# A change to a kernel

A Trainium2 kernel in raw Bass. Each change is traced through the code before it is run; then its result is given, and at the end why.

## The inputs

From the reference program:

~~~python
kernel_name = 'mk_metaformer_d1_conv_nchw256_r2_1e14a9'
~~~

The reference program's inputs, by name, type and shape:

~~~text
x: float32 [32, 128, 56, 56]
L0_conv_w: float32 [128, 128, 3, 3]
L0_conv_b: float32 [128]
L0_conv_gamma: float32 [128]
L0_conv_beta: float32 [128]
L0_ffn_attention_mask: float32 [8, 1, 1, 2048]
L0_ffn_wr: float32 [128, 1]
L0_ffn_br: float32 [1]
L0_ffn_w1: float32 [128, 512]
L0_ffn_b1: float32 [512]
L0_ffn_w2: float32 [512, 128]
L0_ffn_b2: float32 [128]
~~~

## The kernel

This version passes the check below. Parts that the changes do not touch are left out, as marked.

~~~python
import numpy as np
import concourse.bass as bass
from concourse import mybir
from contextlib import ExitStack
C = 128
SIDE = 56
TOK = SIDE * SIDE
ROWS = 8
T = ROWS * SIDE
NCH = TOK // T
TAPS = 9
PAD = SIDE + 2
TILE = 112
NT = TOK // TILE
TPG = T // TILE
HID = 512
NB = HID // C
TOP = max(1, int(0.5 * TOK)) - 1
HALF = (NCH + 1) // 2
CAND = 16
SUB = C // CAND
SLEN = TOK // SUB
# ... lines 23 to 28 stand in the diff
    t = np.zeros((C, K_END), np.float32)
    p, q = np.arange(C)[:, None], np.arange(C)[None, :]
    t[:, K_ID:K_ID + C] = p == q
    t[:, K_CEN:K_CEN + C] = (p == q) - 1.0 / C
    t[:, K_CAND:K_CAND + CAND - 1] = p % CAND == q[:, 1:CAND]
    t[:, K_STRI:K_STRI + C] = p < q
    t[:, K_TRIU:K_TRIU + MR_COLS] = p <= q[:, :MR_COLS]
    t[:, K_ONES:K_ONES + C] = 1.0
    t[:, K_CIDX] = np.arange(C) % CAND
    t[:, K_MHALF:K_END] = -0.5
    return t
POS = 2 * NB * NCH
# ... lines 41 to 45 left out
BASE_AT = [34, 42, 52, 58, 65, 73, 79]
ROUTER_AT = [15, 16, 17, 20, 21, 23, 27]
COUNT_AT = [35, 39, 42, 46, 50, 53, 58, 61]
# ... lines 49 to 57 stand in the diff
    bf16, f16, i32 = mybir.dt.bfloat16, mybir.dt.float16, mybir.dt.int32
    ALU = mybir.AluOpType
    ACT = mybir.ActivationFunctionType
    AX = mybir.AxisListType
    x_v = x_in.rearrange("b c h w -> (b c) (h w)")
    out_v = out.rearrange("b c h w -> (b c) (h w)")
    y_dram = nc.dram_tensor("y_int", [n_img * C, TOK], f16).ap()
    w_dram = nc.dram_tensor("w_row", [n_img, TOK], f32).ap()
    with ExitStack() as ctx:
        def sb(name, shape, dt):
            return ctx.enter_context(nc.sbuf_tensor(name, shape, dt))
        def sem(name):
            return ctx.enter_context(nc.semaphore(name))
# ... lines 71 to 89 stand in the diff
        steps = sb("steps", [C, ROUNDS], f32)
        candc = sb("candc", [C, ROUNDS], f32)
        neg_b = sb("neg_b", [C, 1], f32)
        cand0 = sb("cand0", [C, 1], f32)
        alpha = sb("alpha", [C, 1], f32)
        bn_s = sb("bn_s", [C, 1], f32)
        bn_t = sb("bn_t", [C, 1], f32)
        xb = [sb(f"xb{b}", [C, TOK], f32) for b in range(2)]
# ... lines 98 to 131 stand in the diff
        cnt_c = sb("cnt_c", [C, 1], f16)
        cand_sel = sb("cand_sel", [C, CAND - 1], f16)
        reached = sb("reached", [C, CAND - 1], f32)
        ps = ctx.enter_context(nc.psum_tensor("ps", [C, 8, 512], f32))
        H_BANK, Y_BANK, T_BANK, BC0, BC1 = 0, 4, 5, 6, 7
        CEN_BANK, CONV_BANK = 0, 2
        ties_sb = mk[:, 2, :]
        cnt_ps = ps[:, T_BANK, 0:CAND - 1]
        off_ps = ps[0:MR_ROWS, T_BANK, T:T + 1]
        cw_loaded = sem("cw_loaded")
        kt_loaded = sem("kt_loaded")
        x0_begun = sem("x0_begun")
# ... lines 144 to 151 stand in the diff
        abs_summed = sem("abs_summed")
        cw_signed = sem("cw_signed")
        cw_transposed = sem("cw_transposed")
# ... lines 155 to 175 left out
        var_ready = sem("var_ready")
# ... lines 177 to 180 left out
        rms_ready = sem("rms_ready")
        norm_rows_in = sem("norm_rows_in")
        bc_stats = sem("bc_stats")
        u_ready = sem("u_ready")
        t_ready = sem("t_ready")
        base_ready = sem("base_ready")
# ... lines 187 to 189 left out
        w_taken = sem("w_taken")
# ... lines 191 to 195 left out
        search_step = sem("search_step")
# ... lines 197 to 199 left out
        ties_copied = sem("ties_copied")
        ties_scanned = sem("ties_scanned")
        gate_ready = sem("gate_ready")
# ... lines 203 to 211 stand in the diff
        out_ready = sem("out_ready")
        out_saved = [sem(f"out_saved{b}") for b in range(2)]
        def wait_count(eng, semaphore, value):
            if not (isinstance(value, int) and value <= 0):
                eng.wait_ge(semaphore, value)
        def pairs(eng, body, first, last, lo, hi):
            for n in range(lo, first):
                body(n, n % 2)
            turns = (last - first) // 2
            with eng.Fori(0, turns) as k:
                body(k * 2 + first, first % 2)
                body(k * 2 + (first + 1), (first + 1) % 2)
            for n in range(first + 2 * turns, hi):
                body(n, n % 2)
        def is_int(n):
            return isinstance(n, int)
        def has(n, low=0, high=n_img):
            return not is_int(n) or low <= n < high
        def cut(t, c, size=T):
            return t[:, c * size:(c + 1) * size]
        LOW_PART_AT = [p + 1 for p in NORM_AT]
        def due(table, shift, n, b, pos):
            steps = [table] if is_int(table) else table
            found = []
            for at, m, mb in ((pos, n + shift, (b + shift) % 2), (pos + POS, n + shift - 1, (b + shift + 1) % 2)):
                if at in steps and has(m):
                    found.append((m, mb, steps.index(at)))
            return found
        def done(table, shift, n, pos):
            steps = [table] if is_int(table) else table
# ... lines 242 to 260 stand in the diff
        block = ctx.enter_context(nc.Block())
        @block.sync
        def _(sp):
            sp.dma_start(cw, cw_in.rearrange("o i h w -> o (i h w)")).then_inc(cw_loaded, 16)
            sp.dma_start(xb[0][:, 0:HALF * T], x_v[0:C, 0:HALF * T]).then_inc(x0_begun, 16)
# ... lines 266 to 272 stand in the diff
            sp.dma_start(br_c, br_in.rearrange("(a n) -> a n", a=1).to_broadcast([C, 1])).then_inc(params_in, 16)
            for j in range(NB):
                sp.dma_start(b1c[:, j:j + 1], b1_in[j * C:(j + 1) * C].rearrange("(c a) -> c a", a=1)
                             ).then_inc(params_in, 16)
            def load_x(n, b, part):
                sp.dma_start(xb[b][:, PART[part]], x_v[bass.ds(n * C, C), PART[part]]).then_inc(xy_in[b][part], 16)
            def load_y(n, b, part):
                sp.dma_start(y16[b][:, PART[part]], y_dram[bass.ds(n * C, C), PART[part]]
                             ).then_inc(xy_in[b][part], 16)
            def phase1(n, b):
                sp.wait_ge(split_ready, (n + 1) * NCH)
                if has(n + 2):
                    sp.dma_start(xb[b][:, :], x_v[bass.ds((n + 2) * C, C), :]).then_inc(x_in_s[b], 16)
                else:
                    for part in range(2):
                        load_x(n + 2 - n_img, b, part)
                sp.wait_ge(y_copied, (n + 1) * NCH)
                sp.dma_start(y_dram[bass.ds(n * C, C), :], y16[b][:, :]).then_inc(y_saved[b], 16)
            pairs(sp, phase1, 1, n_img - 2, 0, n_img)
            for b in range(2):
                sp.wait_ge(y_saved[b], 16 * (n_img // 2))
                sp.wait_ge(bn_taken, (n_img - 1 + b) * NCH)
                for part in range(2):
                    load_y(b, b, part)
            def store(n, b, part):
                sp.wait_ge(out_ready, n * NCH + (HALF, NCH)[part])
                sp.dma_start(out_v[bass.ds(n * C, C), PART[part]], yo[b][:, PART[part]]).then_inc(out_saved[b], 16)
            def phase2(n, b):
                if has(n + 2, 2):
                    sp.wait_ge(base_ready, n * NCH + HALF)
                    load_x(n + 2, b, 0)
# ... lines 304 to 320 stand in the diff
                                 wrow[:, :]).then_inc(w_saved, 16)
                    sp.wait_ge(w_saved, (n + 1) * 16)
                    w_n = w_dram[bass.ds(n, 1), :]
                    sp.dma_start(wse[:, :], w_n.rearrange("a (s t) -> s a t", s=SUB).to_broadcast([SUB, CAND, SLEN])
                                 ).then_inc(w_search_in, 16)
                    sp.dma_start(wk[:, :], w_n.rearrange("a (r t) -> (a r) t", t=MR_COLS)).then_inc(w_mask_in, 16)
                if has(n + 2, 2):
                    sp.wait_ge(base_ready, (n + 1) * NCH)
                    load_x(n + 2, b, 1)
                    load_y(n + 2, b, 1)
                if has(n - 1):
                    store(n - 1, 1 - b, 0)
                    store(n - 1, 1 - b, 1)
            pairs(sp, phase2, *P2, -2, n_img + 1)
            for b in range(2):
                sp.wait_ge(out_saved[b], 32 * (n_img // 2))
        @block.gpsimd
# ... lines 338 to 360 stand in the diff
                                                ALU.pow).then_inc(rstd_ready, 1)
                    for m, mb, c in due(RELU_AT, 2, n, b, pos):
                        residual(m, mb, c)
                    for m, mb, c in due(LOW_PART_AT, 1, n, b, pos):
                        if has(m - 1):
# ... lines 366 to 371 stand in the diff
            act.dma_start(kt[:, :], consts).then_inc(kt_loaded, 16)
            act.wait_ge(cw_centred, 1)
            nc.scalar.activation(cwa, cwc, ACT.Abs, accum_out=abs_sum).then_inc(abs_summed, 1)
            nc.scalar.activation(cws, cwc.rearrange("o (i t) -> o t i", t=TAPS),
                                 ACT.Sign).then_inc(cw_signed, 1)
            for t in range(TAPS):
                act.wait_ge(cw_transposed, t + 1)
                nc.scalar.activation(cwT[:, t, :], ps[:, t % 2, 0:C // 2].bitcast(bf16),
                                     ACT.Copy).then_inc(cw_ready, 1)
            def sign(n, b, c):
# ... lines 382 to 388 left out
                bank = CEN_BANK + (b + c) % 2
# ... lines 390 to 394 left out
            def phase1(n, b):
                for c in range(NCH):
                    act.wait_ge(conv_done, n * NCH + c + 1)
                    if c == 0 and has(n - 2):
                        act.wait_ge(y_saved[b], (n - b) * 8)
                        act.wait_ge(bn_taken, (n - 1) * NCH)
                    nc.scalar.activation(cut(y16[b], c), ps[:, CONV_BANK + (b + c) % 2, 0:T],
                                         ACT.Copy).then_inc(y_copied, 1)
                    if has(n + 1):
                        sign(n + 1, 1 - b, c)
            pairs(act, phase1, 3, n_img - 1, 0, n_img)
            act.wait_ge(coef_ready, 2)
            def phase2(n, b):
                for pos in range(POS):
                    slot, j = divmod(pos, 2 * NB)
                    if j < NB and has(n):
                        g = n * NCH + slot
# ... lines 412 to 425 stand in the diff
                        act.wait_ge(y_done, m * NCH + c + 1)
                        if c == 0 and has(m - 2):
                            act.wait_ge(out_saved[mb], (m - mb) * 16)
                        nc.scalar.activation(cut(yo[mb], c), ps[:, Y_BANK, 0:T], ACT.Identity,
                                             bias=b2_c).then_inc(y_taken, 1)
                    for m, mb, c in due(RELU_AT, 2, n, b, pos):
# ... lines 432 to 434 left out
                        nc.scalar.activation(zr[(mb + c) % 2][:, :], cut(y16[mb], c), ACT.Relu,
                                             bias=bn_t[:, :], scale=bn_s[:, :]).then_inc(relu_ready, 1)
                    for m, mb, c in due(LOW_PART_AT, 1, n, b, pos):
                        if has(m - 1):
                            act.wait_ge(h_done, ((m - 1) * NCH + c + 1) * NB)
                            act.wait_ge(w_done, m)
                        act.wait_ge(t_ready, m * NCH + c + 1)
                        nc.scalar.activation(cut(th, c), tr[(mb + c) % 2][:, :], ACT.Copy).then_inc(th_ready, 1)
            pairs(act, phase2, *P2, -2, n_img + 1)
        @block.vector
        def _(dve):
            done = [0]
            def link(ins):
                done[0] += 1
                ins.then_inc(prep, 1)
                dve.wait_ge(prep, done[0])
# ... lines 451 to 453 left out
            V.tensor_copy(centre_r[:, :], kt[:, K_CEN:K_CEN + C]).then_inc(tables_ready, 1)
            def split(n, b, c):
# ... lines 456 to 462 left out
                V.tensor_copy(xh[(b + c) % 2][:, :], cut(xb[b], c)).then_inc(xh_ready, 1)
            def split_low(n, b, c):
                dve.wait_ge(xh_ready, n * NCH + c + 1)
                V.tensor_tensor(xl[(b + c) % 2][:, :], cut(xb[b], c), xh[(b + c) % 2][:, :].bitcast(f32),
                                ALU.subtract).then_inc(split_ready, 1)
# ... lines 468 to 472 left out
            for t in range(TAPS):
                last = V.tensor_scalar(cwc3[:, :, t], cw3[:, :, t], wmean[:, t:t + 1], -1.0, ALU.subtract, ALU.max)
# ... lines 475 to 479 left out
            def batch_stats(n, b, c):
                g = n * NCH + c
                dve.wait_ge(y_copied, g + 1)
                V.bn_stats(bnst[:, bass.ds(g, 1), :], cut(y16[b], c)).then_inc(bn_taken, 1)
            def phase1(n, b):
                for c in range(NCH):
                    if has(n + 1):
                        split(n + 1, 1 - b, c)
                        split_low(n + 1, 1 - b, c)
                    if c:
                        batch_stats(n, b, c - 1)
                    elif has(n - 1):
# ... lines 492 to 509 stand in the diff
            dve.wait_ge(abs_summed, 1)
            link(V.tensor_scalar(alpha[:, :], abs_sum, 1.0 / (C * TAPS), None, ALU.mult))
            link(V.scalar_tensor_tensor(mean_y, bn_mv[:, 0:1], alpha[:, :], cb_c, ALU.mult, ALU.add))
            link(V.tensor_scalar(bn_ve, bn_mv[:, 1:2], alpha[:, :], alpha[:, :], ALU.mult, ALU.mult))
            V.tensor_scalar(bn_ve, bn_ve, EPS, None, ALU.add).then_inc(var_bn_ready, 1)
            link(V.tensor_tensor(bias_d, cb_c, mean_y, ALU.subtract))
            dve.wait_ge(bn_rooted, 1)
# ... lines 517 to 540 stand in the diff
                dve.wait_ge(stat_step, m * STAT_STEPS + j)
            def token_variance(m):
                dve.wait_ge(stats_taken, (m + 1) * NCH)
                V.tensor_tensor(mean2, st[:, :, 1], st[:, :, 4], ALU.add)
                link_stat(V.tensor_tensor(dif, st[:, :, 1], st[:, :, 4], ALU.subtract), m, 1)
# ... lines 546 to 552 stand in the diff
            def split_stats(m):
# ... lines 554 to 561 stand in the diff
                dve.wait_ge(bc_stats, 2 * g + 1)
                V.tensor_tensor(ur[ring][:, :], cut(xb[b], c), ps[:, BC0, 0:T], ALU.mult).then_inc(u_ready, 1)
            def centre_tokens(m, b, c):
                g = m * NCH + c
                ring = (b + c) % 2
                dve.wait_ge(bc_stats, 2 * g + 2)
                dve.wait_ge(u_ready, g + 1)
                wait_count(dve, th_ready, g - 1)
                wait_count(dve, tl_ready, g - 1)
                V.tensor_tensor(tr[ring][:, :], ur[ring][:, :], ps[:, BC1, 0:T], ALU.subtract).then_inc(t_ready, 1)
            def token_base(m, b, c):
# ... lines 573 to 585 stand in the diff
                    dve.wait_ge(w_search_in, (n + 1) * 16)
                else:
                    dve.wait_ge(search_step, n * SEARCH_STEPS + 3 * r)
                with nc.allow_low_precision(reason="integers up to SLEN"):
                    V.tensor_scalar(junk[:, :], wse[:, :], cand0[:, :] if r == 0 else cand_c, None, ALU.is_ge,
                                    ALU.add, accum_out=cnt_c[:, :]).then_inc(part_counts, 1)
            def choose(n, r):
                dve.wait_ge(counts_summed, n * ROUNDS + r + 1)
                V.tensor_scalar(reached[:, :], cnt_ps, float(TOP), None, ALU.is_ge, ALU.add,
# ... lines 595 to 606 stand in the diff
                ins.then_inc(mask_step, 1)
                dve.wait_ge(mask_step, n * MASK_STEPS + j)
            def find_ties(n):
                dve.wait_ge(w_mask_in, (n + 1) * 16)
                V.tensor_scalar(at_least, wk[:, :], lo_c[R, :], 0.0, ALU.subtract, ALU.is_ge)
                link_mask(V.tensor_scalar(above, wk[:, :], lo_c[R, :], steps[R, ROUNDS - 1:ROUNDS],
                                          ALU.subtract, ALU.is_ge), n, 1)
                link_mask(V.tensor_tensor(ties, at_least, above, ALU.subtract), n, 2)
                V.tensor_reduce(rowg_c[R, :], above, AX.X, ALU.add)
                V.tensor_reduce(rowe_c[R, :], ties, AX.X, ALU.add).then_inc(ties_ready, 1)
            def copy_ties(n):
                dve.wait_ge(ties_t, n + 1)
                V.tensor_copy(et[:, :], ps[0:MR_COLS, T_BANK, 0:MR_ROWS])
                V.tensor_copy(off_c[R, :], off_ps).then_inc(ties_copied, 1)
            def gates(n):
                dve.wait_ge(ties_scanned, n + 1)
                dve.wait_ge(ties_copied, n + 1)
                link_mask(V.tensor_scalar(keep, ps[R, T_BANK, C:C + MR_COLS], off_c[R, :], float(TOP),
                                          ALU.add, ALU.is_le), n, 3)
                link_mask(V.tensor_tensor(keep, keep, ties, ALU.mult), n, 4)
# ... lines 627 to 643 stand in the diff
                    rounds = due(COUNT_AT, 0, *at)
                    for m, mb, r in rounds:
                        choose(m, r)
                    for m, mb, _ in due(COUNT_AT[0] - 1, 0, *at):
                        count_above(m, 0)
                    for m, mb, _ in due(MASK_AT, 0, *at):
# ... lines 650 to 656 stand in the diff
                        scale_tokens(m, mb, c)
                    for m, mb, r in rounds:
                        raise_end(m, r)
                    for m, mb, c in due([p + 1 for p in NORM_AT], 1, *at):
                        centre_tokens(m, mb, c)
                    for m, mb, _ in due(STAT_AT - 1, 1, *at):
                        mean_over_std(m)
                    for m, mb, c in due(OUT_AT, -1, *at):
# ... lines 665 to 667 left out
                    for m, mb, _ in due(ROUTER_AT[-1] + 1, 0, *at):
                        take_router(m)
                    for m, mb, _ in due(VAR_AT, 1, *at):
# ... lines 671 to 678 stand in the diff
                        if r + 1 < ROUNDS:
                            count_above(m, r + 1)
                        else:
                            find_ties(m)
            pairs(dve, phase2, *P2, -1, n_img + 1)
        @block.tensor
        def _(pe):
            M = nc.tensor.matmul
# ... lines 687 to 693 left out
            def centre(n, b, c):
# ... lines 695 to 697 left out
                bank = ps[:, CEN_BANK + (b + c) % 2, 0:T]
                M(bank, centre_r[:, :], xh[(b + c) % 2][:, :], start=True, stop=False)
                M(bank, centre_r[:, :], xl[(b + c) % 2][:, :], start=False, stop=True).then_inc(centred, 1)
            def conv(n, b, c):
# ... lines 702 to 704 left out
                bank = ps[:, CONV_BANK + (b + c) % 2, 0:T].rearrange("p (r w) -> p r w", w=SIDE)
                for t in range(TAPS):
                    dy, dx = divmod(t, 3)
                    last = M(bank, cwT[:, t, :], sg[b][:, c * ROWS + dy:c * ROWS + dy + ROWS, dx:dx + SIDE],
                             start=t == 0, stop=t == TAPS - 1)
                last.then_inc(conv_done, 1)
            for c in range(NCH):
                centre(0, 0, c)
            def phase1(n, b):
                for c in range(NCH):
# ... lines 715 to 723 stand in the diff
                pe.wait_ge(x1_ready, m * NCH + c + 1)
                wait_count(pe, t_ready if c % 2 else u_ready, done(NORM_AT, 1, n, pos))
                if c % 2:
                    wait_count(pe, gated, done(OUT_AT, -1, n, pos))
                if c > 1:
                    pe.wait_ge(stats_taken, m * NCH + c - 1)
                for i in range(TPG):
                    lo = c * T + i * TILE
                    last = nc.tensor.transpose(ps[0:TILE, BC0 + c % 2, i * C:(i + 1) * C], xb[b][:, lo:lo + TILE], ident)
                last.then_inc(transposed, 1)
            def router(n, b, c):
                pe.wait_ge(tl_ready, n * NCH + c + 1)
                if c == 0 and has(n - 1):
                    pe.wait_ge(mask_step, (n - 1) * MASK_STEPS + 3)
                bank = ps[:, T_BANK, 0:T]
                for i, (w, t) in enumerate(((wsel_h, th), (wsel_h, tl), (wsel_l, th))):
                    last = M(bank, w[:, C - c:2 * C - c], cut(t, c), start=c == 0 and i == 0,
                             stop=c == NCH - 1 and i == 2)
                if c == NCH - 1:
                    last.then_inc(w_done, 1)
            def rows_of_stats(m, n, pos):
                pe.wait_ge(mr_ready, m + 1)
                wait_count(pe, u_ready, done(NORM_AT, 1, n, pos))
                for q in range(2):
                    last = nc.tensor.transpose(ps[0:NT, BC0, q * C:q * C + TILE], rm[:, q, :],
                                               ident[0:TILE, 0:TILE])
                last.then_inc(stat_rows, 1)
# ... lines 751 to 777 stand in the diff
                M(bank, w1_h[:, blk], cut(tl, c), start=False, stop=False)
                M(bank, w1_l[:, blk], cut(th, c), start=False, stop=True).then_inc(h_done, 1)
            def output(n, b, c, j):
                g = n * NCH + c
                if j == 0:
# ... lines 783 to 793 stand in the diff
                pe.wait_ge(part_counts, n * ROUNDS + r + 1)
                if r == 0:
                    pe.wait_ge(w_taken, n + 1)
                M(cnt_ps, cnt_c[:, :].to_broadcast([C, C]), cand_sel[:, :], start=True,
                  stop=True).then_inc(counts_summed, 1)
            def transpose_ties(n):
                pe.wait_ge(ties_ready, n + 1)
                R = slice(0, MR_ROWS)
                nc.tensor.transpose(ps[0:MR_COLS, T_BANK, 0:MR_ROWS], ties_sb, ident[R, R])
                M(off_ps, kt[R, K_ONES:K_ONES + MR_ROWS], rowg_c[R, :], start=True, stop=False)
                M(off_ps, kt[R, K_STRI:K_STRI + MR_ROWS], rowe_c[R, :], start=False, stop=True).then_inc(ties_t, 1)
# ... lines 805 to 808 left out
            def phase2(n, b):
                for pos in range(POS):
# ... lines 811 to 817 left out
                    at = (n, b, pos)
# ... lines 819 to 852 left out
~~~

## The check

Each version is built for the chip and then run in the instruction-level simulator with its race detector on. The run must end, and the outputs must be finite and agree with the reference within bounds. A version can fail by a data race, a semaphore race, a deadlock, NaN or inf, wrong values, a read of memory that it has not written, or a refusal by the build. The simulator fills memory that was never written with NaN and refuses most reads of bytes that still belong to an earlier tile.

## Change 1, to the kernel above

~~~diff
--- before.py
+++ after.py
@@ -23,6 +23,9 @@
 ROUNDS = 8
 MR_ROWS, MR_COLS = 98, 32
 EPS = 1e-5
+PIECES = 3
+T_SCALE = 1024.0
+W_TOP = 2.0 ** 14
 K_ID, K_CEN, K_STRI, K_TRIU, K_ONES, K_CAND, K_CIDX, K_MHALF, K_END = (
     0, 128, 256, 384, 416, 544, 560, 561, 561 + NT)
 def constants():
@@ -49,9 +52,6 @@
 MASK_AT = 66
 SCAN_AT = 69
 OUT_AT = [19, 24, 29, 33, 38, 45, 52]
-LOW_LAG = 4
-POOL_LOW_BLOCKS = ((0, 1, 2, 3), (1,), (2,), (0, 1, 2, 3), (0, 1, 3), (0, 1, 2, 3), (0, 1, 2, 3))
-POOL_LOW = [(c, j) for c, blocks in enumerate(POOL_LOW_BLOCKS) for j in blocks]
 def block_kernel(nc, consts, x_in, cw_in, cb_in, gamma_in, beta_in, wr_in, br_in, w1_in, b1_in,
                  w2_in, b2_in, out, n_img):
     f32, f32r = mybir.dt.float32, mybir.dt.float32r
@@ -71,19 +71,26 @@
         kt = sb("kt", [C, K_END], f32)
         ident = kt[:, K_ID:K_ID + C]
         centre_r = sb("centre_r", [C, C], f32r)
-        ones_r = sb("ones_r", [C, C], f32r)
+        ones_b = sb("ones_b", [C, C], bf16)
         cwT = sb("cwT", [C, TAPS, C], bf16)
-        w1_h = sb("w1_h", [C, HID], f32r)
-        w1_l = sb("w1_l", [C, HID], f32r)
-        w2_h = sb("w2_h", [C, NB, C], f32r)
-        w2_l = sb("w2_l", [C, NB, C], f32r)
+        w1_h = sb("w1_h", [C, HID], f16)
+        w1_l = sb("w1_l", [C, HID], f16)
+        w1_s = sb("w1_s", [C, HID], f32)
+        w2_c = sb("w2_c", [C, NB, C], f32)
         b1c = sb("b1c", [C, NB], f32)
         cols = sb("cols", [C, 8], f32)
         cb_c, gamma_c, beta_c, b2_c, wr_c, br_c = (cols[:, i:i + 1] for i in range(6))
-        wsel_h = sb("wsel_h", [C, 2 * C], f32r)
-        wsel_l = sb("wsel_l", [C, 2 * C], f32r)
+        wsel_h = sb("wsel_h", [C, 2 * C], f16)
+        wsel_l = sb("wsel_l", [C, 2 * C], f16)
+        wr_s = sb("wr_s", [C, 1], f32)
+        norms = sb("norms", [C, 2], f32)
+        roots = sb("roots", [C, 2], f32)
+        up = sb("up", [C, 2], f32)
+        undo = sb("undo", [C, 2], f32)
         sm = sb("sm", [C, 32], f32)
-        (wr2, bound2, bound, half, abs_sum, bn_ve, bn_r, mean_y, bias_d) = (sm[:, i:i + 1] for i in range(9))
+        (bound, abs_sum, bn_ve, bn_r, mean_y, bias_d) = (sm[:, i:i + 1] for i in range(6))
+        half = sm[:, 6:8]
+        squares = sm[:, 8:10]
         wmean = sm[:, 16:16 + TAPS]
         bn_mv = sm[:, 26:28]
         ident_b = sb("ident_b", [C, C], bf16)
@@ -98,34 +105,33 @@
         y16 = [sb(f"y16{b}", [C, TOK], f16) for b in range(2)]
         base = [sb(f"base{b}", [C, TOK], f32) for b in range(2)]
         yo = [sb(f"yo{b}", [C, TOK], f32) for b in range(2)]
-        th = sb("th", [C, TOK], f32r)
-        tl = sb("tl", [C, TOK], f32r)
+        th = sb("th", [C, TOK], f16)
+        tl = sb("tl", [C, TOK], f16)
         sg = [yo[b][:, 0:PAD * PAD // 2].bitcast(bf16).rearrange("p (r w) -> p r w", w=PAD) for b in range(2)]
         bnst = base[0][:, 0:n_img * NCH * 6].rearrange("p (g s) -> p g s", s=6)
-        xh = [th[:, b * T:(b + 1) * T] for b in range(2)]
-        xl = [tl[:, b * T:(b + 1) * T] for b in range(2)]
+        xh = [sb(f"xh{b}", [C, T], f32r) for b in range(2)]
+        xl = [sb(f"xl{b}", [C, T], f32r) for b in range(2)]
         zr = [sb(f"zr{b}", [C, T], f32) for b in range(2)]
         ur = [sb(f"ur{b}", [C, T], f32) for b in range(2)]
         tr = [sb(f"tr{b}", [C, T], f32) for b in range(2)]
-        hs = sb("hs", [C, NB, T], f32)
-        hh = [sb(f"hh{b}", [C, NB, T], f32r) for b in range(2)]
-        hl = [sb(f"hl{b}", [C, NB, T], f32r) for b in range(2)]
+        hs = [sb(f"hs{b}", [C, NB, T], f32) for b in range(2)]
         cw, cwc = (o[:, TOK - C * TAPS:TOK] for o in yo)
         cwa = base[1][:, 0:C * TAPS]
         cws = base[1][:, C * TAPS:C * TAPS * 3 // 2].bitcast(bf16).rearrange("o (t i) -> o t i", i=C)
         w1_f = base[1][:, 2 * C * TAPS:2 * C * TAPS + HID]
-        w2_f = base[0][:, TOK - HID:TOK].rearrange("p (n d) -> p n d", d=C)
-        rows = sb("rows", [C, TOK], f32r)
+        rows = sb("rows", [C, TOK], bf16)
         st = sb("st", [TILE, NT, 6], f32)
         stw = sb("stw", [TILE, 6, NT], f32)
         rm = sb("rm", [TILE, 2, NT], f32)
-        rms = sb("rms", [NT, 2, 2, TILE], f32r)
+        rms = sb("rms", [NT, PIECES, 2, TILE], bf16)
+        rrest = sb("rrest", [NT, 2, TILE], f32)
         wrow = sb("wrow", [NCH, T], f32)
         wse = sb("wse", [C, SLEN], f32)
         junk = sb("junk", [C, SLEN], bf16)
         wk = sb("wk", [MR_ROWS, MR_COLS], f32)
         mk = sb("mk", [MR_ROWS, 8, MR_COLS], f32)
-        mks = sb("mks", [MR_ROWS, 2, MR_COLS], f32r)
+        mks = sb("mks", [MR_ROWS, PIECES, MR_COLS], bf16)
+        grest = sb("grest", [MR_ROWS, MR_COLS], f32)
         et = sb("et", [MR_COLS, MR_ROWS], f32)
         srch = sb("srch", [C, 8], f32)
         lo_c, cand_c, rowg_c, rowe_c, off_c, idx_c = (srch[:, i:i + 1] for i in range(6))
@@ -144,8 +150,8 @@
         params_in = sem("params_in")
         prep = sem("prep")
         prep_pool = sem("prep_pool")
-        wr2_ready = sem("wr2_ready")
-        wr2_summed = sem("wr2_summed")
+        squares_ready = sem("squares_ready")
+        squares_summed = sem("squares_summed")
         bound_ready = sem("bound_ready")
         bound_rooted = sem("bound_rooted")
         cw_centred = sem("cw_centred")
@@ -203,9 +209,7 @@
         gate_rows_in = sem("gate_rows_in")
         bc_gate = sem("bc_gate")
         h_done = sem("h_done")
-        hh_ready = sem("hh_ready")
-        hl_dve = sem("hl_dve")
-        hl_pool = sem("hl_pool")
+        h_ready = sem("h_ready")
         y_done = sem("y_done")
         y_taken = sem("y_taken")
         gated = sem("gated")
@@ -242,19 +246,7 @@
             if is_int(n):
                 return sum((m - shift) * POS + p < n * POS + pos for m in range(n_img) for p in steps)
             return (n + shift) * len(steps) + (sum(p < pos for p in steps) - sum(p - POS >= pos for p in steps))
-        low_blocks = {True: sorted(POOL_LOW),
-                      False: sorted({(c, j) for c in range(NCH) for j in range(NB)} - set(POOL_LOW))}
-        def wait_low(eng, n, c, j):
-            on_pool = (c, j) in POOL_LOW
-            rank, total = low_blocks[on_pool].index((c, j)), len(low_blocks[on_pool])
-            eng.wait_ge(hl_pool if on_pool else hl_dve, n * total + rank + 1)
-        def low_hidden(eng, ops, n, b, pos, on_pool):
-            c, j = divmod(pos - LOW_LAG, 2 * NB)
-            if j < NB and c >= 0 and ((c, j) in POOL_LOW) == on_pool and has(n):
-                eng.wait_ge(hh_ready, (n * NCH + c) * NB + j + 1)
-                ops.tensor_tensor(hl[(b + c) % 2][:, j, :], hs[:, j, :], hh[(b + c) % 2][:, j, :].bitcast(f32),
-                                  ALU.subtract).then_inc(hl_pool if on_pool else hl_dve, 1)
-        MASK_STEPS = 7
+        MASK_STEPS = 9
         PART = (slice(0, HALF * T), slice(HALF * T, TOK))
         P1 = (1, n_img - 1)
         P2 = (3, n_img - 3)
@@ -266,7 +258,7 @@
             sp.dma_start(xb[0][:, HALF * T:TOK], x_v[0:C, HALF * T:TOK]).then_inc(x_in_s[0], 16)
             sp.dma_start(xb[1][:, :], x_v[C:2 * C, :]).then_inc(x_in_s[1], 16)
             sp.dma_start(w1_f, w1_in).then_inc(params_in, 16)
-            sp.dma_start(w2_f, w2_in.rearrange("(n p) d -> p n d", p=C)).then_inc(params_in, 16)
+            sp.dma_start(w2_c[:, :, :], w2_in.rearrange("(n p) d -> p n d", p=C)).then_inc(params_in, 16)
             for i, p in enumerate((cb_in, gamma_in, beta_in, b2_in)):
                 sp.dma_start(cols[:, i:i + 1], p.rearrange("(c a) -> c a", a=1)).then_inc(params_in, 16)
             sp.dma_start(wr_c, wr_in).then_inc(params_in, 16)
@@ -304,17 +296,15 @@
                     load_y(n + 2, b, 0)
                 if has(n - 1):
                     sp.wait_ge(gate_ready, n)
-                    for s in range(2):
-                        sp.dma_start(rows[64 + s:65 + s, :].bitcast(f32)
-                                     .rearrange("a (r t) -> a r t", t=MR_COLS),
-                                     mks[:, s, :].bitcast(f32)).then_inc(gate_rows_in, 16)
+                    for s in range(PIECES):
+                        sp.dma_start(rows[64 + s:65 + s, :].rearrange("a (r t) -> a r t", t=MR_COLS),
+                                     mks[:, s, :]).then_inc(gate_rows_in, 16)
                 if has(n + 1):
                     sp.wait_ge(rms_ready, n + 2)
                     for q in range(2):
-                        for s in range(2):
-                            sp.dma_start(rows[32 * q + s:32 * q + s + 1, :].bitcast(f32)
-                                         .rearrange("a (j p) -> a j p", p=TILE),
-                                         rms[:, s, q, :].bitcast(f32)).then_inc(norm_rows_in, 16)
+                        for s in range(PIECES):
+                            sp.dma_start(rows[32 * q + s:32 * q + s + 1, :].rearrange("a (j p) -> a j p", p=TILE),
+                                         rms[:, s, q, :]).then_inc(norm_rows_in, 16)
                 if has(n):
                     sp.wait_ge(w_taken, n + 1)
                     sp.dma_start(w_dram[bass.ds(n, 1), :].rearrange("a (c t) -> (a c) t", t=T),
@@ -338,23 +328,28 @@
         def _(pool):
             for b in range(2):
                 nc.gpsimd.memset(sg[b], 0.0).then_inc(border_clear, 1)
-            nc.gpsimd.memset(wsel_h[:, :].bitcast(f32), 0.0).then_inc(prep_pool, 1)
-            nc.gpsimd.memset(wsel_l[:, :].bitcast(f32), 0.0).then_inc(prep_pool, 1)
+            nc.gpsimd.memset(wsel_h[:, :], 0.0).then_inc(prep_pool, 1)
+            nc.gpsimd.memset(wsel_l[:, :], 0.0).then_inc(prep_pool, 1)
+            pool.wait_ge(bound_ready, 1)
+            nc.gpsimd.tensor_tensor(roots[:, :], norms[:, :], half, ALU.pow).then_inc(bound_rooted, 1)
             pool.wait_ge(var_bn_ready, 1)
             nc.gpsimd.tensor_tensor(bn_r, bn_ve, kt[:, K_MHALF:K_MHALF + 1], ALU.pow).then_inc(bn_rooted, 1)
-            pool.wait_ge(bound_ready, 1)
-            nc.gpsimd.tensor_tensor(bound, bound2, half, ALU.pow).then_inc(bound_rooted, 1)
             def residual(n, b, c):
                 pool.wait_ge(relu_ready, n * NCH + c + 1)
                 nc.gpsimd.tensor_tensor(cut(xb[b], c), cut(xb[b], c), zr[(b + c) % 2][:, :],
                                         ALU.add).then_inc(x1_ready, 1)
             def low_part(n, b, c):
                 pool.wait_ge(th_ready, n * NCH + c + 1)
-                nc.gpsimd.tensor_tensor(cut(tl, c), tr[(b + c) % 2][:, :], cut(th, c).bitcast(f32),
+                nc.gpsimd.tensor_tensor(cut(tl, c), tr[(b + c) % 2][:, :], cut(th, c),
                                         ALU.subtract).then_inc(tl_ready, 1)
+            def add_base(m, b, c):
+                g = m * NCH + c
+                pool.wait_ge(gated, g + 1)
+                pool.wait_ge(base_ready, g + 1)
+                nc.gpsimd.tensor_tensor(cut(yo[b], c), cut(yo[b], c), cut(base[b], c),
+                                        ALU.add).then_inc(out_ready, 1)
             def phase2(n, b):
                 for pos in range(POS):
-                    low_hidden(pool, nc.gpsimd, n, b, pos, True)
                     for m, mb, _ in due(VAR_AT + 1, 1, n, b, pos):
                         pool.wait_ge(var_ready, m + 1)
                         nc.gpsimd.tensor_tensor(rm[:, 0, :], stw[:, 5, :], kt[0:TILE, K_MHALF:K_END],
@@ -366,6 +361,8 @@
                             pool.wait_ge(h_done, ((m - 1) * NCH + c + 1) * NB)
                             pool.wait_ge(w_done, m)
                         low_part(m, mb, c)
+                    for m, mb, c in due([p + 1 for p in OUT_AT], -1, n, b, pos):
+                        add_base(m, mb, c)
             pairs(pool, phase2, *P2, -2, n_img + 1)
         @block.scalar
         def _(act):
@@ -412,14 +409,9 @@
                         act.wait_ge(h_done, g * NB + j + 1)
                         if j == 0:
                             wait_count(act, y_done, g - 1)
-                        if slot > 0:
-                            wait_low(act, n, slot - 1, j)
-                        elif has(n - 1):
-                            wait_low(act, n - 1, NCH - 1, j)
-                        nc.scalar.activation(hs[:, j, :], ps[:, H_BANK + j, 0:T],
-                                             ACT.Gelu_apprx_tanh, bias=b1c[:, j:j + 1])
-                        nc.scalar.activation(hh[(b + slot) % 2][:, j, :], ps[:, H_BANK + j, 0:T],
-                                             ACT.Gelu_apprx_tanh, bias=b1c[:, j:j + 1]).then_inc(hh_ready, 1)
+                        nc.scalar.activation(hs[(b + slot) % 2][:, j, :], ps[:, H_BANK + j, 0:T],
+                                             ACT.Gelu_apprx_tanh, bias=b1c[:, j:j + 1],
+                                             scale=undo[:, 1:2]).then_inc(h_ready, 1)
                     if j == 2 * NB - 1 and (has(n) and slot > 0 or slot == 0 and has(n - 1)):
                         c = (slot - 1) % NCH
                         m, mb = (n, b) if slot > 0 else (n - 1, 1 - b)
@@ -492,18 +484,40 @@
                         batch_stats(n - 1, 1 - b, NCH - 1)
             phase1(0, 0)
             dve.wait_ge(params_in, 16 * N_PARAMS)
-            V.tensor_tensor(wr2, wr_c, wr_c, ALU.mult).then_inc(wr2_ready, 1)
+            V.tensor_copy(cand_sel[:, :], kt[:, K_CAND:K_CAND + CAND - 1])
+            V.tensor_copy(ones_b[:, :], kt[:, K_ONES:K_ONES + C])
             V.memset(half, 0.5)
-            V.tensor_copy(cand_sel[:, :], kt[:, K_CAND:K_CAND + CAND - 1])
-            V.tensor_copy(w1_h[:, :], w1_f)
-            V.tensor_copy(w2_h[:, :, :], w2_f)
-            V.tensor_copy(ones_r[:, :], kt[:, K_ONES:K_ONES + C])
+            V.tensor_tensor(squares[:, 0:1], wr_c, wr_c, ALU.mult)
+            link(V.tensor_tensor(w1_s[:, :], w1_f, w1_f, ALU.mult))
+            V.tensor_reduce(squares[:, 1:2], w1_s[:, :], AX.X, ALU.add).then_inc(squares_ready, 1)
+            phase1(1, 1)
+            dve.wait_ge(squares_summed, 1)
+            link(V.tensor_scalar(norms[:, :], ps[:, BC0, 0:2], float(C), 1e-30, ALU.mult, ALU.add))
+            V.tensor_scalar(norms[:, 1:2], norms[:, 1:2], 1.0 / C, None, ALU.mult).then_inc(bound_ready, 1)
+            phase1(2, 0)
+            dve.wait_ge(bound_rooted, 1)
+            link(V.tensor_scalar(undo[:, :].bitcast(i32), roots[:, :].bitcast(i32), 0x7F800000, None,
+                                 ALU.bitwise_and))
+            link(V.tensor_scalar(undo[:, :], undo[:, :], 1.0 / W_TOP, None, ALU.mult))
+            link(V.reciprocal(up[:, :], undo[:, :]))
+            V.tensor_scalar(undo[:, :], undo[:, :], 1.0 / T_SCALE, None, ALU.mult)
+            V.tensor_scalar(w1_s[:, :], w1_f, up[:, 1:2], None, ALU.mult)
+            link(V.tensor_scalar(wr_s[:, :], wr_c, up[:, 0:1], None, ALU.mult))
             dve.wait_ge(prep_pool, 2)
-            link(V.tensor_copy(wsel_h[:, C:C + 1], wr_c))
-            V.tensor_tensor(w1_l[:, :], w1_f, w1_h[:, :].bitcast(f32), ALU.subtract)
-            V.tensor_tensor(w2_l[:, :, :], w2_f, w2_h[:, :, :].bitcast(f32), ALU.subtract)
-            link(V.tensor_tensor(wsel_l[:, C:C + 1], wr_c, wsel_h[:, C:C + 1].bitcast(f32), ALU.subtract))
-            pairs(dve, phase1, *P1, 1, n_img)
+            V.tensor_copy(w1_h[:, :], w1_s[:, :])
+            link(V.tensor_copy(wsel_h[:, C:C + 1], wr_s[:, :]))
+            V.tensor_tensor(w1_l[:, :], w1_s[:, :], w1_h[:, :], ALU.subtract)
+            link(V.tensor_tensor(wsel_l[:, C:C + 1], wr_s[:, :], wsel_h[:, C:C + 1], ALU.subtract))
+            link(V.scalar_tensor_tensor(lo_c, br_c, -1.0, br_c, ALU.mult, ALU.max))
+            link(V.tensor_tensor(bound, roots[:, 0:1], lo_c, ALU.add))
+            link(V.tensor_scalar(bound.bitcast(i32), bound.bitcast(i32), 0x7F800000, None, ALU.bitwise_and))
+            link(V.tensor_scalar(neg_b[:, :], bound, -2.0, None, ALU.mult))
+            for r in range(ROUNDS):
+                last = V.tensor_scalar(steps[:, r:r + 1], neg_b[:, :], -2.0 / CAND ** (r + 1), None, ALU.mult)
+            link(last)
+            link(V.tensor_scalar(candc[:, :], steps[:, :], kt[:, K_CIDX:K_CIDX + 1], None, ALU.mult))
+            link(V.tensor_tensor(cand0[:, :], neg_b[:, :], candc[:, 0:1], ALU.add))
+            pairs(dve, phase1, 3, n_img - 1, 3, n_img)
             batch_stats(n_img - 1, (n_img - 1) % 2, NCH - 1)
             dve.wait_ge(bn_taken, n_img * NCH)
             link(V.bn_aggr(bn_mv, bnst[:, :, :]))
@@ -517,24 +531,12 @@
             link(V.tensor_tensor(bn_r, bn_r, gamma_c, ALU.mult))
             V.tensor_tensor(bn_s[:, :], bn_r, alpha[:, :], ALU.mult).then_inc(coef_ready, 1)
             V.scalar_tensor_tensor(bn_t[:, :], bias_d, bn_r, beta_c, ALU.mult, ALU.add).then_inc(coef_ready, 1)
-            dve.wait_ge(wr2_summed, 1)
-            V.tensor_scalar(bound2, ps[:, BC0, 0:1], float(C), 1e-30, ALU.mult, ALU.add).then_inc(bound_ready, 1)
-            link(V.scalar_tensor_tensor(lo_c, br_c, -1.0, br_c, ALU.mult, ALU.max))
-            dve.wait_ge(bound_rooted, 1)
-            link(V.tensor_tensor(bound, bound, lo_c, ALU.add))
-            link(V.tensor_scalar(bound.bitcast(i32), bound.bitcast(i32), 0x7F800000, None, ALU.bitwise_and))
-            link(V.tensor_scalar(neg_b[:, :], bound, -2.0, None, ALU.mult))
-            for r in range(ROUNDS):
-                last = V.tensor_scalar(steps[:, r:r + 1], neg_b[:, :], -2.0 / CAND ** (r + 1), None, ALU.mult)
-            link(last)
-            link(V.tensor_scalar(candc[:, :], steps[:, :], kt[:, K_CIDX:K_CIDX + 1], None, ALU.mult))
-            link(V.tensor_tensor(cand0[:, :], neg_b[:, :], candc[:, 0:1], ALU.add))
             def tile_stats(m, c):
                 dve.wait_ge(transposed, m * NCH + c + 1)
                 for i in range(TPG):
                     last = V.bn_stats(st[:, c * TPG + i, :], ps[0:TILE, BC0 + c % 2, i * C:(i + 1) * C])
                 last.then_inc(stats_taken, 1)
-            STAT_STEPS = 4
+            STAT_STEPS = 6
             mean2, dif, m2sum, sq, var_c, ve_c = (stw[:, i, :] for i in range(6))
             def link_stat(ins, m, j):
                 ins.then_inc(stat_step, 1)
@@ -546,7 +548,8 @@
                 V.tensor_tensor(m2sum, st[:, :, 2], st[:, :, 5], ALU.add)
                 link_stat(V.tensor_tensor(sq, dif, dif, ALU.mult), m, 2)
                 link_stat(V.scalar_tensor_tensor(var_c, sq, C / 4.0, m2sum, ALU.mult, ALU.add), m, 3)
-                V.tensor_scalar(ve_c, var_c, 1.0 / C, EPS, ALU.mult, ALU.add).then_inc(var_ready, 1)
+                V.tensor_scalar(ve_c, var_c, 1.0 / C / T_SCALE ** 2, EPS / T_SCALE ** 2, ALU.mult,
+                                ALU.add).then_inc(var_ready, 1)
             def mean_over_std(m):
                 dve.wait_ge(rstd_ready, m + 1)
                 V.scalar_tensor_tensor(rm[:, 1, :], mean2, 0.5, rm[:, 0, :], ALU.mult, ALU.mult).then_inc(mr_ready, 1)
@@ -554,8 +557,9 @@
                 dve.wait_ge(stat_rows, m + 1)
                 src = ps[0:NT, BC0, 0:2 * C].rearrange("j (q p) -> j q p", q=2)[:, :, 0:TILE]
                 link_stat(V.tensor_copy(rms[:, 0, :, :], src), m, 4)
-                V.tensor_tensor(rms[:, 1, :, :], src, rms[:, 0, :, :].bitcast(f32),
-                                ALU.subtract).then_inc(rms_ready, 1)
+                link_stat(V.tensor_tensor(rrest[:, :, :], src, rms[:, 0, :, :], ALU.subtract), m, 5)
+                link_stat(V.tensor_copy(rms[:, 1, :, :], rrest[:, :, :]), m, 6)
+                V.tensor_tensor(rms[:, 2, :, :], rrest[:, :, :], rms[:, 1, :, :], ALU.subtract).then_inc(rms_ready, 1)
             def scale_tokens(m, b, c):
                 g = m * NCH + c
                 ring = (b + c) % 2
@@ -573,13 +577,14 @@
                 g = m * NCH + c
                 ring = (b + c) % 2
                 dve.wait_ge(t_ready, g + 1)
-                V.tensor_tensor(cut(base[b], c), cut(xb[b], c), tr[ring][:, :], ALU.add).then_inc(base_ready, 1)
+                V.scalar_tensor_tensor(cut(base[b], c), tr[ring][:, :], 1.0 / T_SCALE, cut(xb[b], c), ALU.mult,
+                                       ALU.add).then_inc(base_ready, 1)
             def take_router(n):
                 dve.wait_ge(w_done, n + 1)
                 if has(n - 1):
                     dve.wait_ge(w_saved, n * 16)
-                V.tensor_scalar(wrow[:, :], ps[0:NCH, T_BANK, 0:T], br_c[0:NCH, :], None,
-                                ALU.add).then_inc(w_taken, 1)
+                V.tensor_scalar(wrow[:, :], ps[0:NCH, T_BANK, 0:T], undo[0:NCH, 0:1], br_c[0:NCH, :],
+                                ALU.mult, ALU.add).then_inc(w_taken, 1)
             SEARCH_STEPS = 3 * ROUNDS - 1
             def count_above(n, r):
                 if r == 0:
@@ -595,12 +600,12 @@
                                 accum_out=idx_c).then_inc(search_step, 1)
             def raise_end(n, r):
                 dve.wait_ge(search_step, n * SEARCH_STEPS + 3 * r + 1)
-                V.scalar_tensor_tensor(lo_c, idx_c, steps[:, r:r + 1], neg_b[:, :] if r == 0 else lo_c,
-                                       ALU.mult, ALU.add).then_inc(search_step, 1)
+                V.tensor_scalar(lo_c, idx_c, steps[:, r:r + 1], neg_b[:, :] if r == 0 else lo_c,
+                                ALU.mult, ALU.add).then_inc(search_step, 1)
             def next_candidate(n, r):
                 dve.wait_ge(search_step, n * SEARCH_STEPS + 3 * r + 2)
                 if r + 1 < ROUNDS:
-                    V.tensor_tensor(cand_c, lo_c, candc[:, r + 1:r + 2], ALU.add).then_inc(search_step, 1)
+                    V.tensor_scalar(cand_c, lo_c, candc[:, r + 1:r + 2], None, ALU.add).then_inc(search_step, 1)
             above, at_least, ties, keep, chosen, gate = (mk[:, i, :] for i in range(6))
             R = slice(0, MR_ROWS)
             def link_mask(ins, n, j):
@@ -627,17 +632,14 @@
                 link_mask(V.tensor_tensor(chosen, above, keep, ALU.add), n, 5)
                 link_mask(V.tensor_tensor(gate, chosen, wk[:, :], ALU.mult), n, 6)
                 link_mask(V.tensor_copy(mks[:, 0, :], gate), n, 7)
-                V.tensor_tensor(mks[:, 1, :], gate, mks[:, 0, :].bitcast(f32), ALU.subtract).then_inc(gate_ready, 1)
+                link_mask(V.tensor_tensor(grest[:, :], gate, mks[:, 0, :], ALU.subtract), n, 8)
+                link_mask(V.tensor_copy(mks[:, 1, :], grest[:, :]), n, 9)
+                V.tensor_tensor(mks[:, 2, :], grest[:, :], mks[:, 1, :], ALU.subtract).then_inc(gate_ready, 1)
             def apply_gate(m, b, c):
                 g = m * NCH + c
                 dve.wait_ge(bc_gate, g + 1)
                 dve.wait_ge(y_taken, g + 1)
                 V.tensor_tensor(cut(yo[b], c), cut(yo[b], c), ps[:, BC1, 0:T], ALU.mult).then_inc(gated, 1)
-            def add_base(m, b, c):
-                g = m * NCH + c
-                dve.wait_ge(gated, g + 1)
-                dve.wait_ge(base_ready, g + 1)
-                V.tensor_tensor(cut(yo[b], c), cut(yo[b], c), cut(base[b], c), ALU.add).then_inc(out_ready, 1)
             def phase2(n, b):
                 for pos in range(POS):
                     at = (n, b, pos)
@@ -650,7 +652,6 @@
                         copy_ties(m)
                     for m, mb, _ in due(SCAN_AT, 0, *at):
                         gates(m)
-                    low_hidden(dve, V, n, b, pos, False)
                     for m, mb, c in due(TRANSPOSE_AT, 1, *at):
                         tile_stats(m, c)
                     for m, mb, c in due(NORM_AT, 1, *at):
@@ -671,8 +672,6 @@
                         token_variance(m)
                     for m, mb, _ in due(STAT_AT, 1, *at):
                         split_stats(m)
-                    for m, mb, c in due([p + 1 for p in OUT_AT], -1, *at):
-                        add_base(m, mb, c)
                     for m, mb, c in due(BASE_AT, 1, *at):
                         token_base(m, mb, c)
                     for m, mb, r in rounds:
@@ -715,9 +714,10 @@
                     conv(n, b, c)
                     if has(n + 1):
                         centre(n + 1, 1 - b, c)
-            pairs(pe, phase1, *P1, 0, n_img)
-            pe.wait_ge(wr2_ready, 1)
-            M(ps[:, BC0, 0:1], kt[:, K_ONES:K_ONES + C], wr2, start=True, stop=True).then_inc(wr2_summed, 1)
+            phase1(0, 0)
+            pe.wait_ge(squares_ready, 1)
+            M(ps[:, BC0, 0:2], kt[:, K_ONES:K_ONES + C], squares, start=True, stop=True).then_inc(squares_summed, 1)
+            pairs(pe, phase1, *P1, 1, n_img)
             pe.wait_ge(y_copied, n_img * NCH)
             pe.wait_ge(bn_taken, n_img * NCH)
             def transposes(m, b, c, n, pos):
@@ -751,27 +751,27 @@
             def spread_stats(m, b, c, n, pos):
                 g = m * NCH + c
                 if c == 0:
-                    pe.wait_ge(norm_rows_in, (m + 1) * 64)
+                    pe.wait_ge(norm_rows_in, (m + 1) * 2 * PIECES * 16)
                 wait_count(pe, u_ready, g)
                 wait_count(pe, stats_taken, done(TRANSPOSE_AT, 1, n, pos + 1))
                 wait_count(pe, rms_ready, done(STAT_AT, 1, n, pos + 1))
-                M(ps[:, BC0, 0:T], ones_r[0:2, :], cut(rows[0:2, :], c), start=True, stop=True).then_inc(bc_stats, 1)
+                M(ps[:, BC0, 0:T], ones_b[0:PIECES, :], cut(rows[0:PIECES, :], c), start=True, stop=True).then_inc(bc_stats, 1)
                 wait_count(pe, t_ready, g)
                 wait_count(pe, gated, done(OUT_AT, -1, n, pos + 1))
-                M(ps[:, BC1, 0:T], ones_r[32:34, :], cut(rows[32:34, :], c), start=True, stop=True).then_inc(bc_stats, 1)
+                M(ps[:, BC1, 0:T], ones_b[32:32 + PIECES, :], cut(rows[32:32 + PIECES, :], c), start=True, stop=True).then_inc(bc_stats, 1)
             def spread_gates(m, b, c, n, pos):
                 g = m * NCH + c
                 if c == 0:
-                    pe.wait_ge(gate_rows_in, (m + 1) * 32)
+                    pe.wait_ge(gate_rows_in, (m + 1) * PIECES * 16)
                 wait_count(pe, gated, g)
                 wait_count(pe, t_ready, done(NORM_AT, 1, n, pos))
                 wait_count(pe, stats_taken, done(TRANSPOSE_AT, 1, n, pos + 1))
-                M(ps[:, BC1, 0:T], ones_r[64:66, :], cut(rows[64:66, :], c), start=True, stop=True).then_inc(bc_gate, 1)
+                M(ps[:, BC1, 0:T], ones_b[64:64 + PIECES, :], cut(rows[64:64 + PIECES, :], c), start=True, stop=True).then_inc(bc_gate, 1)
             def hidden(n, b, c, j):
                 g = n * NCH + c
                 if j == 0:
                     pe.wait_ge(tl_ready, g + 1)
-                wait_count(pe, hh_ready, (g - 1) * NB + j + 1)
+                wait_count(pe, h_ready, (g - 1) * NB + j + 1)
                 bank = ps[:, H_BANK + j, 0:T]
                 blk = slice(j * C, (j + 1) * C)
                 M(bank, w1_h[:, blk], cut(th, c), start=True, stop=False)
@@ -783,11 +783,8 @@
                     wait_count(pe, y_taken, g)
                 first, final = j == 0, j == NB - 1
                 bank = ps[:, Y_BANK, 0:T]
-                wait_low(pe, n, c, j)
-                high, low = hh[(b + c) % 2][:, j, :], hl[(b + c) % 2][:, j, :]
-                M(bank, w2_h[:, j, :], high, start=first, stop=False)
-                M(bank, w2_h[:, j, :], low, start=False, stop=False)
-                last = M(bank, w2_l[:, j, :], high, start=False, stop=final)
+                pe.wait_ge(h_ready, g * NB + j + 1)
+                last = M(bank, w2_c[:, j, :], hs[(b + c) % 2][:, j, :], start=first, stop=final)
                 if j == NB - 1:
                     last.then_inc(y_done, 1)
             def sum_counts(n, r):
~~~

### Trace

1. The hunks, in order.
 - Constants `PIECES`, `T_SCALE`, `W_TOP` arrive and the `LOW_LAG` tables go.
 - SBUF: `ones_b` is bf16; `w1_*`, `wsel_*`, `th`, `tl` are f16; `w2_c` is f32. `norms`, `roots`, `up`, `undo` are new. `xh`/`xl` get their own memory, `hs` becomes a ring of two, and `hh`/`hl` go.
 - `rows`, `rms`, `mks` become three bf16 pieces, with `rrest` and `grest`.
 - Semaphores: `squares_*` and `h_ready` replace older ones.
 - `MASK_STEPS` is 9 and `STAT_STEPS` is 6.
 - SP: row DMAs are per piece.
 - Pool: `roots` comes before `bn_r`, and `add_base` moves here.
 - ACT: one Gelu with `scale=undo[:, 1:2]`.
 - DVE: setup is spread between `phase1(0..2)`; statistics, router and search instructions are reshaped; `add_base` is removed.
 - PE: the squares matmul follows `phase1(0, 0)`, `output` uses one f32 matmul, and spreads use K=3.

2. Space. `hs`+`hh`+`hl` took 5 x 4 x 448 x 4 = 35840 bytes; two `hs` take 14336. `th`, `tl` and `rows` each halve from 12544 bytes. The additions (`xh`/`xl` 7168, `w1_s` 2048, small columns) are far smaller, so the total falls.

3. Does the new setup order deadlock? DVE does `phase1(0,0)`, increments `squares_ready`, does `phase1(1,1)`, then waits `squares_summed`. PE does `phase1(0,0)`, waits `squares_ready`, multiplies, then runs images 1 onward. Neither asks for a later step of the other. Pool waits `bound_ready` before `var_bn_ready`, and DVE produces them in that order. DVE covers images 0, 1, 2 and then `pairs(dve, phase1, 3, n_img - 1, 3, n_img)`; inside, b = 1 then 0, matching 3 and 4. The matmul writes BC0, bank 6, while phase 1 uses banks 0 to 3. Closed.

4. Are the setup operands complete when read? `squares[:, 0:1]` and `half` precede the linked `w1_s`. `norms` is linked before its column 1 is rescaled, and `bound_ready` follows. `undo` is linked before `up`; its last scaling precedes the linked `wr_s`. `wsel_*` is zeroed under `prep_pool` 2. ACT reads `undo` after `coef_ready` 2, later in DVE's stream. `w1_f` in `base[1]` is read before phase 2 overwrites it. Closed.

5. Does the arithmetic scale back? `ve_c` is divided by 1024², so power -0.5 gives 1024/std and `tr` is 1024t. With |t| at most sqrt(128) = 11.3, the value is about 11600, inside f16. `up` = 2^14/2^e, and every weight is below 2^(e+1), so the scaled weight stays below 2^15. `undo` holds 2^e/2^14/1024, used by the Gelu and by `take_router`. `token_base` multiplies `tr` by 1/1024. Two f16 pieces carry about 22 bits, three bf16 pieces about 24. Values hold.

6. Row counts. Norm rows: 2 x 3 DMAs x 16 = 96 = `2 * PIECES * 16`. Gate rows: 3 x 16 = 48. The rows are 0..2, 32..34 and 64..66, and each matmul takes both operands from the same start partition. `link_stat` uses 1 to 6 and `link_mask` 1 to 9, matching the constants; image 1's first mask wait is 9+1 = 10, and its first statistics wait is 6+1 = 7.

7. The `hs` ring. Chunk g uses slot (b+slot)%2, which is g%2 since NCH is 7. At j == 0 ACT waits `y_done` ≥ g-1, so chunk g-2, the slot's last reader, is finished. PE waits `h_ready` g*4+j+1 before reading. The f32 by f32 matmul writes 448 fp32 columns, 1792 bytes, within a bank. `tensor_scalar` with two f32 pointer scalars in `raise_end` meets the same-dtype rule. Closed.

8. `add_base` on Pool. Data into it: it waits `gated` g+1 and `base_ready` g+1, then increments `out_ready`, which SP awaits before `store`. The last trip n = n_img handles image n_img-1, and Pool's `pairs` reaches it. Forward order is complete.

9. Who keeps `base[b]` intact until Pool has read it? In phase n, `due(BASE_AT, 1)` makes DVE write image n+1 and `due(OUT_AT+1, -1)` makes Pool read image n-1. Both have the same parity, so the same `base` buffer. Chunk 0 is read at Pool position 20 and written at DVE position 34; chunk 1 at 25 and 42; chunk 2 at 30 and 52; chunk 3 at 34 and 58. Before, both stood on DVE. Now `token_base` waits only `dve.wait_ge(t_ready, g + 1)`, an increment made by DVE itself. There is no wait on `out_ready` there. The Trainium skill's overview says the engines run in parallel and synchronise only through semaphores, so position numbers order nothing.

10. Is there an indirect order? `centre_tokens` waits `tl_ready` g-1, a Pool increment. For chunk 2 and later that is `low_part` of image n+1, chunk c-2. It can cover the corresponding `add_base` where its position lies later, and it waits `w_done` of image n, whose last router step is at 27. For chunk 1, g-1 means `low_part(n, 6)`. `centre_tokens` and `low_part` share position `NORM_AT[6]+1`, and centre must precede `BASE_AT[6]` = 79, so that Pool step is at or before 79-56 = 23. It precedes `add_base(n-1, 1)` at 25 and says nothing about it.

11. Other Pool signals after position 25. `residual(n+2, ...)` raises `x1_ready`, which might reach DVE through ACT, but at n = n_img-2 `has(n+2)` is false and ordinary entries vanish. `tl_ready` for chunk 0 of image n+1 is first demanded by DVE at centre of chunk 2. `out_ready` goes to SP and then to ACT for a later image's `yo`. What remains is `rstd_ready` at `VAR_AT + 1`, which DVE awaits before `NORM_AT[0]`. It would cover chunk 1 only if `VAR_AT` is at least 25. The lines giving `VAR_AT` and `NORM_AT` are left out. Between it and the centring at or before 34 must fit the power, the transpose, the split and six row DMAs, so a value that late looks tight.

12. Correction of scope: steps 9 to 11 show no direct wait and no unconditional indirect path; the race on chunk 1 rests on a position not printed. The removed `hl_pool` waits, which used to tie PE to Pool often, no longer help.

13. Weighing. Counts, scaling, rings and setup order close. The riskiest new access is Pool's read of `base[b]` against DVE's rewrite for the image two later, which lost its same-engine order and received no wait. The likely first failure is a write-after-read race there. A pass would need `rstd_ready` late enough to order it by accident.

Verdict before the run: it fails with a data race (chance of passing: 42 in 100).

### Result

The version failed with a data race.

~~~text
RaceCondition: Single-core race (core 0)
WRITE(base0) without proper synchronization with prior op READ(base0) which is Pool instruction #55, but this WRITE is only synchronized with Pool instructions through #53.
Prior Instruction I-555 :  PL TensorTensor wait:S[base_ready]>=2 out=[dt.float32@yo0_set+448:[[3136, 128], [1, 448]]] in=[dt.float32@yo0_set+448:[[3136, 128], [1, 448]], dt.float32@base0_set+448:[[3136, 128], [1, 448]]] op=AluOpType.add  update:S[out_ready]++1
Current Instruction I-3517 : DVE TensorScalarPtr wait:S[t_ready]>=16 out=[dt.float32@base0_set+448:[[3136, 128], [1, 448]]] in=[dt.float32@tr1_set:[[448, 128], [1, 448]], 0.0009765625, dt.float32@xb0_set+448:[[3136, 128], [1, 448]]] op0=AluOpType.mult reverse0=False op1=AluOpType.add reverse1=False apply_transpose=False is_tensor_scalar_addr=False is_scalar_tensor_tensor=True is_tensor_tensor_scan=False negate_second_output=False  update:S[base_ready]++1
~~~

## Trying a fix

Step 9 found it: DVE `token_base` for image 2, chunk 1 (`t_ready` >= 16) overwrites `base0` while Pool's `add_base` for image 0, chunk 1 (`base_ready` >= 2, Pool #55) may still read it; DVE has synchronised only through #53. The write needs `out_ready` >= 2.

~~~diff
--- before.py
+++ after.py
@@ -578,4 +578,5 @@
                 ring = (b + c) % 2
                 dve.wait_ge(t_ready, g + 1)
+                wait_count(dve, out_ready, g + 1 - 2 * NCH)
                 V.scalar_tensor_tensor(cut(base[b], c), tr[ring][:, :], 1.0 / T_SCALE, cut(xb[b], c), ALU.mult,
                                        ALU.add).then_inc(base_ready, 1)
~~~

Chunk g reuses the memory of chunk g-14, whose Pool read raises `out_ready` to g-13, so every rewrite is now ordered. Images 0 and 1 give no positive count and `wait_count` skips them. No deadlock is expected: each Pool add stands at `OUT_AT` + 1, at least 14 positions before its `BASE_AT`. The remaining risk is a fault in later images or in the narrower arithmetic, hidden by the first race. Chance of passing: 85 in 100.

The patched version passed the check.

The run confirms the cause: the added wait alone made the check pass, in the simulator, since the patched version was not run on a chip. It cures the fault. Each write waits for the Pool add that reads the same chunk two images earlier and for no later one. The move to Pool stays; DVE gives up only the freedom to run ahead of that read. The printed lines show no other place to mend.

## Why change 1 failed

A buffer's next writer must be ordered behind its last reader. Before the change both accesses stood on DVE, with `add_base` ahead of the `centre_tokens` whose `t_ready` increment `token_base` waits for, so that wait covered the read. The rule comes from the code and from the Trainium skill's big-picture page: unsynchronised access to the same memory is a real hazard. A chip could add image 2's base into image 0's output if Pool fell behind. How often that would happen was not measured.

The trace in hindsight. Step 9 decided it, and step 10 showed that the `tl_ready` wait leaves chunk 1 open, the chunk in the message. Step 10 passed over chunk 0, where the same wait reaches only `low_part(n, 5)` and so does not order that chunk's read either. Step 1's `w1_*` is too wide: `w1_h` and `w1_l` are f16, but the new `w1_s` is f32, as step 2's 2048 bytes assume. Step 11 rested on left-out lines: `VAR_AT`, `NORM_AT`, and `x1_ready` reaching DVE "through ACT"; the printed wait on `x1_ready` is PE's, in `transposes`. The result settles that doubt: with all paths counted, DVE is ordered only through Pool #53, so neither `rstd_ready` nor `x1_ready` covers the read. The patched version differs from the failing one only by the added wait, which supports the steps that closed, as far as the simulator goes.

To carry over. When an instruction moves to another engine, look beyond the data it waits for. For each buffer it reads, find the next writer; for each buffer it writes, find the next reader and the next writer. Check that each such access, on the same engine or on another, is ordered behind the moved instruction. The order may come from a wait on a semaphore that the moved instruction, or, where both are compute instructions, a later one on its new engine, increments, or from a chain of such waits through other engines.
